# Attention pipeline reordering: each quad's four probability transposes run one body later on TensorE, with the ACT, Pool and DVE schedules, seam, drain and query wait moved to match

A Trainium2 kernel in raw Bass, reviewed for correctness before it was run.

## The reference

~~~python
import numpy as np
import jax
import jax.numpy as jnp
def _softmax(x, axis=-1):
    return jax.nn.softmax(x, axis=axis)
def _gelu(x):
    return jax.nn.gelu(x, approximate=True)
def _silu(x):
    return jax.nn.silu(x)
def _sigmoid(x):
    return jax.nn.sigmoid(x)
def _layernorm(x, axis=-1, eps=1e-5):
    m = jnp.mean(x, axis=axis, keepdims=True)
    v = jnp.var(x, axis=axis, keepdims=True)
    return (x - m) / jnp.sqrt(v + eps)
def _scatter_add(tgt, idx, src, axis=0):
    return tgt.at[idx].add(src)
def _segment_sum(src, seg, n):
    return jax.ops.segment_sum(src, seg, n)
kernel_name = 'mk_conv_preact_d1_conv_nchw128_cfd58e'
def setup_inputs(seed: int = 0):
    np.random.seed(seed)
    _w = jnp.asarray
    def _rec_inputs():
        import jax
        import jax.numpy as jnp
        _gk = jax.random.key(seed)
        x = -0.0003929 + 0.9999 * jax.random.normal(jax.random.fold_in(_gk, 1), (2, 128, 256, 256), jnp.float32)
        return x
    x = _rec_inputs()
    def _L0_conv_setup():
        import jax, jax.numpy as jnp
        import numpy as np
        BS = 4
        NH = 8
        DH = 32
        DIN = 128
        DOUT = 128
        H = 256
        W = 256
        B = 2
        key = jax.random.key(seed)
        k1, k2, k3 = jax.random.split(key, 3)
        x = jax.random.normal(k1, (B, DIN, H, W), jnp.float32)
        w_in = jax.random.normal(k2, (3 * NH * DH, DIN), jnp.float32) * 0.05
        b_in = jnp.full((3 * NH * DH,), 0.01, jnp.float32)
        w_out = jax.random.normal(k3, (DOUT, NH * DH), jnp.float32) * 0.05
        b_out = jnp.full((DOUT,), 0.01, jnp.float32)
        d = jnp.abs(jnp.arange(4 * BS, dtype=jnp.float32) - 2 * BS) ** 2.0
        vals = 1.0 / 16.0 * (d[:, None] + d[None, :]).reshape(-1)
        pce = jnp.tile(vals[None, :], (NH, 1)).astype(jnp.float32)
        return {'x': x, 'w_in': w_in, 'b_in': b_in, 'w_out': w_out, 'b_out': b_out, 'pce': pce}
    _L0_conv_all = _L0_conv_setup()
    _L0_conv_in = {k: v for k, v in _L0_conv_all.items() if k in ('w_in', 'b_in', 'w_out', 'b_out', 'pce', )}
    del _L0_conv_all
    return {
        "x": x,
        "L0_conv_w_in": _L0_conv_in["w_in"],
        "L0_conv_b_in": _L0_conv_in["b_in"],
        "L0_conv_w_out": _L0_conv_in["w_out"],
        "L0_conv_b_out": _L0_conv_in["b_out"],
        "L0_conv_pce": _L0_conv_in["pce"],
    }
def reference(x, L0_conv_w_in, L0_conv_b_in, L0_conv_w_out, L0_conv_b_out, L0_conv_pce):
    import jax
    import jax.numpy as jnp
    def _L0_conv_ref(x, w_in, b_in, w_out, b_out, pce):
        import jax, jax.numpy as jnp
        import numpy as np
        BS = 4
        NH = 8
        DH = 32
        DIN = 128
        DOUT = 128
        H = 256
        W = 256
        B = 2
        Bx, din, Hx, Wx = x.shape
        hb = Wx // BS
        vb = Hx // BS
        xt = jnp.swapaxes(x, 1, 3)
        xt = xt.reshape(Bx, hb, BS, vb, BS, din).transpose(0, 1, 3, 2, 4, 5)
        proj = xt @ w_in.T + b_in
        q = proj[..., :NH * DH]
        kv = proj[..., NH * DH:]
        kv = jnp.pad(kv, ((0, 0), (1, 1), (1, 1), (0, 0), (0, 0), (0, 0)))
        kv = jnp.concatenate((kv[:, :-2], kv[:, 1:-1], kv[:, 2:]), axis=3)
        kv = jnp.concatenate((kv[:, :, :-2], kv[:, :, 1:-1], kv[:, :, 2:]), axis=4)
        q = q.reshape(Bx, hb, vb, BS * BS, NH, DH).swapaxes(3, 4)
        k = kv[..., :NH * DH].reshape(Bx, hb, vb, 9 * BS * BS, NH, DH).swapaxes(3, 4)
        v = kv[..., NH * DH:].reshape(Bx, hb, vb, 9 * BS * BS, NH, DH).swapaxes(3, 4)
        a0 = jnp.arange(BS)
        a1 = jnp.arange(3 * BS)
        net = a1[None, :] + BS - a0[:, None]
        idx = (4 * BS * net)[:, None, :, None] + net[None, :, None, :]
        idx = idx.reshape(BS * BS, 9 * BS * BS)
        bias = pce[:, idx]
        ex = jnp.zeros((hb, 3 * BS), bool).at[0, :BS].set(True).at[-1, 2 * BS:].set(True)
        ey = jnp.zeros((vb, 3 * BS), bool).at[0, :BS].set(True).at[-1, 2 * BS:].set(True)
        blocked = ex[:, None, :, None] | ey[None, :, None, :]
        cut = jnp.where(blocked, jnp.inf, 0.0).reshape(hb, vb, 1, 1, 9 * BS * BS)
        amask = -(bias[None, None] + cut)
        scale = 1.0 / jnp.sqrt(jnp.float32(DH))
        scores = jnp.einsum('bhvnqd,bhvnkd->bhvnqk', q, k) * scale + amask
        attn = jax.nn.softmax(scores, axis=-1)
        out = jnp.einsum('bhvnqk,bhvnkd->bhvnqd', attn, v)
        out = out.swapaxes(3, 4).reshape(Bx, hb, vb, BS * BS, NH * DH)
        out = out @ w_out.T + b_out
        out = out.reshape(Bx, hb, vb, BS, BS, DOUT).swapaxes(2, 3).reshape(Bx, Wx, Hx, DOUT)
        return jnp.swapaxes(out, 1, 3)
    def _gn(v, G=32, eps=1e-5):
        B_, C_, H_, W_ = v.shape
        g = v.reshape(B_, G, C_ // G, H_, W_)
        m = jnp.mean(g, axis=(2, 3, 4), keepdims=True)
        s = jnp.var(g, axis=(2, 3, 4), keepdims=True)
        return ((g - m) / jnp.sqrt(s + eps)).reshape(v.shape)
    def _ln_c(v, eps=1e-6):
        m = jnp.mean(v, axis=1, keepdims=True)
        s = jnp.var(v, axis=1, keepdims=True)
        return (v - m) / jnp.sqrt(s + eps)
    def _ln_t(v, eps=1e-5):
        m = jnp.mean(v, axis=-1, keepdims=True)
        s = jnp.var(v, axis=-1, keepdims=True)
        return (v - m) / jnp.sqrt(s + eps)
    def _to_tokens(v):
        B_, C_, H_, W_ = v.shape
        return v.reshape(B_, C_, H_ * W_).transpose(0, 2, 1)
    def _from_tokens(t, like):
        B_, C_, H_, W_ = like.shape
        return t.transpose(0, 2, 1).reshape(B_, C_, H_, W_)
    x = x + _L0_conv_ref(_gn(x), L0_conv_w_in, L0_conv_b_in, L0_conv_w_out, L0_conv_b_out, L0_conv_pce)
    return x
_drawn_inputs = setup_inputs
def setup_inputs(seed=0):
    import zlib
    import numpy as np
    out = dict(_drawn_inputs(seed))
    spreads = {'L0_conv_b_in': (0.009999999776482582, 0.2), 'L0_conv_b_out': (0.009999999776482582, 0.2)}
    factors = {}
    for name, (base, spread) in spreads.items():
        noise = np.random.default_rng([zlib.crc32(name.encode()), seed]).standard_normal(out[name].shape)
        drawn = base * np.exp(spread * noise) if base else spread * noise
        out[name] = jnp.asarray(drawn.astype(out[name].dtype))
    for name, factor in factors.items():
        out[name] = (out[name] * factor).astype(out[name].dtype)
    return out
~~~

## The kernel before

This version passed the check below.

~~~python
from contextlib import ExitStack
import concourse.bass as bass
from concourse import mybir
from concourse.alu_op_type import AluOpType as ALU
BATCH, CH, HEIGHT, WIDTH = 2, 128, 256, 256
HEADS, HEAD_DIM, BLOCK = 8, 32, 4
GROUP_CH = 4
EPS = 1e-5
SCALE = HEAD_DIM ** -0.5
PARTS = 128
HG = 2
HPG = HEADS // HG
QB = BLOCK * BLOCK
WIN = 3 * BLOCK
STRIP = 2 * BLOCK
KROWS = STRIP + 2 * BLOCK
STRIPS = HEIGHT // STRIP
ALL_STRIPS = BATCH * STRIPS
QUADS = WIDTH // (4 * BLOCK)
STEPS = QUADS + 1
SPAN = 4 * BLOCK
PAD = 3 * BLOCK
XCOLS = STEPS * SPAN
BLOCKED = 1.0e30
BIG = 3.0e38
STAT_ROWS = 16
STAT_LOADS = HEIGHT // STAT_ROWS
STAT_PIECE = 512
STAT_PIECES = STAT_ROWS * WIDTH // STAT_PIECE
def build(nc, x, w_in_t, b_in_c, w_out_t, b_out_c, pce, ident_d, group_avg_d, head_mask_d, out):
    f32 = mybir.dt.float32
    ACT = mybir.ActivationFunctionType
    ctx = ExitStack()
    with ctx:
        def sb(name, shape):
            return ctx.enter_context(nc.sbuf_tensor(name, shape, f32))
        def pb(name):
            return ctx.enter_context(nc.psum_tensor(name, [PARTS, 512], f32))
        def sem(name):
            return ctx.enter_context(nc.semaphore(name))
        w_in = sb("w_in", [PARTS, 3 * HEADS * HEAD_DIM])
        w_out = sb("w_out", [PARTS, HG, CH])
        b_in = sb("b_in", [PARTS, 3 * HG])
        b_out = sb("b_out", [PARTS, 1])
        ident = sb("ident", [PARTS, PARTS])
        group_avg = sb("group_avg", [PARTS, PARTS])
        head_mask = sb("head_mask", [PARTS, HPG])
        stats = sb("stats", [PARTS, BATCH * STAT_LOADS * STAT_PIECES, 6])
        stat_in = sb("stat_in", [PARTS, 2, STAT_ROWS * WIDTH])
        moments = sb("moments", [PARTS, BATCH, 2])
        var_eps = sb("var_eps", [PARTS, BATCH])
        minus_half = sb("minus_half", [PARTS, BATCH])
        norm_all = sb("norm_all", [PARTS, BATCH, 2])
        norm_now = sb("norm_now", [PARTS, 2])
        bias_raw = sb("bias_raw", [PARTS, WIN, WIN])
        bias_all = sb("bias_all", [PARTS, 2, 2, 3, WIN, WIN])
        bias_now = sb("bias_now", [PARTS, 2, 3, WIN, WIN])
        x_strip = sb("x_strip", [PARTS, 2, KROWS, XCOLS])
        y_strip = sb("y_strip", [PARTS, STRIP, WIDTH])
        xh = sb("xh", [PARTS, 2, SPAN, KROWS])
        k_win = sb("k_win", [PARTS, 2, HG, 6 * BLOCK, KROWS])
        v_sb = sb("v_sb", [PARTS, 2, 2, HEADS * HEAD_DIM])
        q_lin = sb("q_lin", [PARTS, HG, 8 * QB])
        q_diag = sb("q_diag", [PARTS, 2, HG, 2, 4, HPG * QB])
        probs = sb("probs", [PARTS, 2, 4, 2, 4 * BLOCK, KROWS])
        minus_max = sb("minus_max", [PARTS, 2, 8])
        row_sum = sb("row_sum", [PARTS, 2, 8])
        inv_sum = sb("inv_sum", [PARTS, 2, 8])
        pt_sb = sb("pt_sb", [PARTS, 2, 4, 2, 2, PARTS])
        o_sb = sb("o_sb", [PARTS, HG, 8 * QB])
        k_bank, v_bank, q_bank, o_bank = pb("k_bank"), pb("v_bank"), pb("q_bank"), pb("o_bank")
        s_bank = [pb("s_bank0"), pb("s_bank1")]
        t_bank = [pb("t_bank0"), pb("t_bank1")]
        loaded_const = sem("loaded_const")
        bias_in = sem("bias_in")
        stat_loaded = [sem("stat_loaded0"), sem("stat_loaded1")]
        stat_read = [sem("stat_read0"), sem("stat_read1")]
        dve_step = sem("dve_step")
        avg_in, avg_out, var_ready, rstd_ready = sem("avg_in"), sem("avg_out"), sem("var_ready"), sem("rstd_ready")
        cleared_pool = sem("cleared_pool")
        x_loaded = sem("x_loaded")
        y_stored = sem("y_stored")
        xh_ready = sem("xh_ready")
        k_made, k_ready, k_carried = sem("k_made"), sem("k_ready"), sem("k_carried")
        q_made, q_biased, q_ready = sem("q_made"), sem("q_biased"), sem("q_ready")
        v_made, v_ready = sem("v_made"), sem("v_ready")
        s_made = sem("s_made")
        biased = sem("biased")
        exp_done = sem("exp_done")
        inverted = sem("inverted")
        normed = sem("normed")
        t_made = sem("t_made")
        pt_act, pt_dve = sem("pt_act"), sem("pt_dve")
        o_made, o_ready, y_made, y_ready = sem("o_made"), sem("o_ready"), sem("y_made"), sem("y_ready")
        N_CONST = 7
        N_BIAS = QB
        START = 1
        def at(n):
            return n + START
        def step_no(G, u):
            return G * STEPS + u
        def quad_no(G, t):
            return G * QUADS + t
        def over_strips(eng, prologue, body, seam, drain, last_strip=lambda: None):
            def quads(G):
                body(G, 0, 0)
                with eng.Fori(0, QUADS // 2 - 1) as k:
                    body(G, k * 2 + 1, 1)
                    body(G, k * 2 + 2, 0)
                body(G, QUADS - 1, 1)
            prologue(0)
            with eng.Fori(0, ALL_STRIPS - 1) as G:
                quads(G)
                seam(G)
            last_strip()
            quads(ALL_STRIPS - 1)
            drain(ALL_STRIPS - 1)
        def window(par, i, r):
            return probs[:, par, i, r, BLOCK * (i % 2):BLOCK * (i % 2) + WIN, BLOCK * r:BLOCK * r + WIN]
        first = lambda t: isinstance(t, int) and t == 0
        last = lambda t: isinstance(t, int) and t == QUADS - 1
        block = ctx.enter_context(nc.Block())
        @block.sync
        def _(sp):
            for produced in (x_loaded, y_stored):
                sp.sem_inc(produced, START)
            for dst, src in ((w_in[:], w_in_t), (w_out[:], w_out_t), (b_in[:], b_in_c), (b_out[:], b_out_c),
                             (ident[:], ident_d), (group_avg[:], group_avg_d), (head_mask[:], head_mask_d)):
                sp.dma_start(dst, src).then_inc(loaded_const, 16)
            for b in range(BATCH):
                with sp.Fori(0, STAT_LOADS // 2) as n:
                    for par in range(2):
                        sp.wait_ge(stat_read[par], at(n + b * STAT_LOADS // 2))
                        src = x[b, :, bass.ds((n * 2 + par) * STAT_ROWS, STAT_ROWS), :]
                        sp.dma_start(stat_in[:, par, :], src.rearrange("c h w -> c (h w)")).then_inc(stat_loaded[par], 16)
            def load(G, b, row0, rows, to_row):
                sp.wait_ge(x_loaded, at(G * 16))
                sp.dma_start(x_strip[:, bass.ds(G % 2, 1), to_row:to_row + rows, PAD:PAD + WIDTH]
                             .rearrange("c a h w -> c (a h) w"),
                             x[b, :, bass.ds(row0, rows), :]).then_inc(x_loaded, 16)
            def store(G, b, g):
                sp.wait_ge(y_ready, at(quad_no(G + 1, 0)))
                sp.dma_start(out[b, :, bass.ds(g * STRIP, STRIP), :].rearrange("c h w -> c (h w)"),
                             y_strip[:].rearrange("c h w -> c (h w)")).then_inc(y_stored, 16)
            sp.wait_ge(cleared_pool, 1)
            load(0, 0, 0, KROWS - BLOCK, BLOCK)
            for b in range(BATCH):
                base = b * STRIPS
                with sp.Fori(0, STRIPS - 2) as g:
                    sp.wait_ge(y_ready, at(quad_no(g + base, 0)))
                    load(g + (base + 1), b, g * STRIP + (STRIP - BLOCK), KROWS, 0)
                    store(g + base, b, g)
                sp.wait_ge(y_ready, at(quad_no(base + STRIPS - 2, 0)))
                load(base + STRIPS - 1, b, HEIGHT - KROWS + BLOCK, KROWS - BLOCK, 0)
                store(base + STRIPS - 2, b, STRIPS - 2)
                if b + 1 < BATCH:
                    sp.wait_ge(y_ready, at(quad_no(base + STRIPS - 1, 0)))
                    load(base + STRIPS, b + 1, 0, KROWS - BLOCK, BLOCK)
                store(base + STRIPS - 1, b, STRIPS - 1)
            sp.wait_ge(y_stored, at(16 * ALL_STRIPS))
        @block.tensor
        def _(pe):
            for made in (k_made, q_made, v_made, s_made, t_made, o_made, y_made):
                pe.sem_inc(made, START)
            pe.wait_ge(loaded_const, 16 * N_CONST)
            pe.wait_ge(avg_in, 1)
            nc.tensor.matmul(o_bank[:, 0:2 * BATCH], group_avg[:], moments[:].rearrange("p b m -> p (b m)"),
                             start=True, stop=True).then_inc(avg_out, 1)
            def project_k(G, u, par):
                pe.wait_ge(xh_ready, at(step_no(G, u) + 1))
                pe.wait_ge(k_ready, at(step_no(G, u)))
                for g in range(HG):
                    c0 = (HG + g) * PARTS
                    mm = nc.tensor.matmul(k_bank[:, g * 256:(g + 1) * 256], w_in[:, c0:c0 + PARTS],
                                          xh[:, par].rearrange("p w h -> p (w h)"), start=True, stop=True)
                mm.then_inc(k_made, 1)
            def project_q(G, u, par):
                pe.wait_ge(q_biased, at(step_no(G, u)))
                xq = xh[:, par, :, BLOCK:BLOCK + STRIP].rearrange("p w (r h) -> p r w h", h=BLOCK)
                for g in range(HG):
                    mm = nc.tensor.matmul(q_bank[:, g * 128:(g + 1) * 128], w_in[:, g * PARTS:(g + 1) * PARTS],
                                          xq, start=True, stop=True)
                mm.then_inc(q_made, 1)
            def project_v(G, u, par):
                pe.wait_ge(v_ready, at(step_no(G, u)))
                for c in range(2):
                    mm = nc.tensor.matmul(v_bank[:, c * 256:(c + 1) * 256],
                                          xh[:, par, c * 8:(c + 1) * 8, :].rearrange("p w h -> p (w h)"),
                                          w_in[:, 2 * HG * PARTS:], start=True, stop=True)
                mm.then_inc(v_made, 1)
            def scores(G, t, par, i):
                J = quad_no(G, t)
                if i == 0:
                    pe.wait_ge(k_ready, at(step_no(G, t) + 2))
                    pe.wait_ge(k_carried, at(step_no(G, t) + 1))
                    pe.wait_ge(q_ready, at(step_no(G, t) + 2))
                pe.wait_ge(biased, at(J * 8 if first(t) and i < 2 else J * 8 + 2 * (i - 1)))
                for r in range(2):
                    for g in range(HG):
                        mm = nc.tensor.matmul(
                            s_bank[i % 2][64 * g:64 * (g + 1), 144 * r:144 * (r + 1)],
                            q_diag[:, par, g, r, 3] if i == 0 else q_diag[:, 1 - par, g, r, i - 1],
                            k_win[:, par, g, BLOCK * i:BLOCK * i + WIN, BLOCK * r:BLOCK * r + WIN],
                            start=True, stop=True)
                mm.then_inc(s_made, 1)
            def transposes(G, t, par, i):
                J = quad_no(G, t)
                pe.wait_ge(normed, at(J * 8 + 2 * i + 2))
                pe.wait_ge(pt_act if i % 2 == 0 else pt_dve, at(J * 2 + i // 2))
                for r in range(2):
                    for slot in range(2):
                        half = 1 - slot if i < 2 else slot
                        mm = nc.tensor.transpose(t_bank[i % 2][:, (2 * r + slot) * 128:(2 * r + slot + 1) * 128],
                                                 probs[:, par, i, r, half * 8:(half + 1) * 8, :].rearrange("p w h -> p (w h)"),
                                                 ident[:])
                mm.then_inc(t_made, 1)
            def weigh_v(G, t, par):
                J = quad_no(G, t)
                pe.wait_ge(pt_act, at(J * 2 + 2))
                pe.wait_ge(pt_dve, at(J * 2 + 2))
                pe.wait_ge(v_ready, at(step_no(G, t) + 2))
                pe.wait_ge(y_ready, at(J))
                for g in range(HG):
                    for v, i0, i1, slot in ((v_sb[:, 1 - par, 0], 0, 4, 0), (v_sb[:, par, 1], 0, 2, 1),
                                            (v_sb[:, 1 - par, 1], 2, 4, 1)):
                        for h in range(HPG):
                            c0 = (g * HPG + h) * QB
                            p = pt_sb[:, par, i0:i1, :, slot, c0:c0 + QB].rearrange("p i r q -> p r i q")
                            o = o_bank[32 * h:32 * (h + 1), g * 128:(g + 1) * 128].rearrange("p (r i q) -> p r i q", r=2, i=4)
                            mm = nc.tensor.matmul(
                                o[:, :, i0:i1, :],
                                v[:, (g * HPG + h) * HEAD_DIM:(g * HPG + h + 1) * HEAD_DIM], p,
                                start=slot == 0, stop=i0 == 2)
                mm.then_inc(o_made, 1)
            def project_out(G, t, par):
                pe.wait_ge(o_ready, at(quad_no(G, t) + 1))
                for g in range(HG):
                    o = o_sb[:, g].rearrange("p (r iw h) -> p r h iw", r=2, h=BLOCK)
                    mm = nc.tensor.matmul(o_bank[:, 256:384], w_out[:, g], o, start=g == 0, stop=g == HG - 1)
                mm.then_inc(y_made, 1)
            def prologue(G):
                for u in range(2):
                    project_k(G, u, u)
                    project_q(G, u, u)
                project_v(G, 0, 0)
            def body(G, t, par):
                scores(G, t, par, 0)
                if not first(t):
                    transposes(G, t - 1, 1 - par, 2)
                scores(G, t, par, 1)
                if not last(t):
                    project_k(G, t + 2, par)
                if not first(t):
                    transposes(G, t - 1, 1 - par, 3)
                if not last(t):
                    project_q(G, t + 2, par)
                if not first(t):
                    weigh_v(G, t - 1, 1 - par)
                scores(G, t, par, 2)
                transposes(G, t, par, 0)
                scores(G, t, par, 3)
                transposes(G, t, par, 1)
                project_v(G, t + 1, 1 - par)
                if not first(t):
                    project_out(G, t - 1, 1 - par)
            def seam(G):
                t, par = QUADS - 1, 1
                transposes(G, t, par, 2)
                project_k(G + 1, 0, 0)
                transposes(G, t, par, 3)
                project_q(G + 1, 0, 0)
                weigh_v(G, t, par)
                project_k(G + 1, 1, 1)
                project_q(G + 1, 1, 1)
                project_v(G + 1, 0, 0)
                project_out(G, t, par)
            def drain(G):
                transposes(G, QUADS - 1, 1, 2)
                transposes(G, QUADS - 1, 1, 3)
                weigh_v(G, QUADS - 1, 1)
                project_out(G, QUADS - 1, 1)
            over_strips(pe, prologue, body, seam, drain)
        @block.scalar
        def _(act):
            for q in range(QB):
                ww, hh = q // BLOCK, q % BLOCK
                src = bass.AP(pce.tensor, 16 * (BLOCK - ww) + (BLOCK - hh), [[256, HEADS], [16, WIN], [1, WIN]])
                act.dma_start(bias_raw[q::QB], src).then_inc(bias_in, 16)
            act.wait_ge(loaded_const, 16 * N_CONST)
            for produced in (k_ready, q_biased, exp_done, pt_act, o_ready):
                act.sem_inc(produced, START)
            def keep_k(G, u, par):
                U = step_no(G, u)
                act.wait_ge(k_made, at(U + 1))
                if isinstance(u, int) and u < 2:
                    act.wait_ge(s_made, at(G * (4 * QUADS)))
                    act.wait_ge(k_carried, at(G * STEPS))
                else:
                    act.wait_ge(s_made, at(4 * (quad_no(G, u) - 2)))
                    act.wait_ge(k_carried, at(U - 1))
                for g in range(HG):
                    ins = nc.scalar.activation(
                        k_win[:, 1 - par, g, 2 * BLOCK:, :].rearrange("p w h -> p (w h)"),
                        k_bank[:, g * 256:(g + 1) * 256],
                        ACT.Identity, bias=b_in[:, HG + g:HG + g + 1])
                ins.then_inc(k_ready, 1)
            def bias_q(G, u):
                act.wait_ge(q_made, at(step_no(G, u) + 1))
                act.wait_ge(q_ready, at(step_no(G, u)))
                for g in range(HG):
                    ins = nc.scalar.activation(q_lin[:, g], q_bank[:, g * 128:(g + 1) * 128],
                                               ACT.Identity, bias=b_in[:, g:g + 1])
                ins.then_inc(q_biased, 1)
            def exps(G, t, par, i):
                J = quad_no(G, t)
                for r in range(2):
                    n = 2 * i + r
                    act.wait_ge(biased, at(J * 8 + n + 1))
                    w = window(par, i, r)
                    nc.scalar.activation(w, w, ACT.Exp, bias=minus_max[:, par, n:n + 1], scale=-1.0,
                                         accum_out=row_sum[:, par, n:n + 1]).then_inc(exp_done, 1)
            def keep_pt(G, t, par, i):
                act.wait_ge(t_made, at(quad_no(G, t) * 4 + i + 1))
                nc.scalar.activation(pt_sb[:, par, i].rearrange("p r s c -> p (r s c)"), t_bank[i % 2][:],
                                     ACT.Identity).then_inc(pt_act, 1)
            def keep_o(G, t):
                J = quad_no(G, t)
                act.wait_ge(o_made, at(J + 1))
                act.wait_ge(y_made, at(J))
                for g in range(HG):
                    ins = nc.scalar.activation(o_sb[:, g], o_bank[:, g * 128:(g + 1) * 128], ACT.Identity,
                                               bias=b_in[:, 2 * HG + g:2 * HG + g + 1])
                ins.then_inc(o_ready, 1)
            def prologue(G):
                for u in range(2):
                    keep_k(G, u, u)
                    bias_q(G, u)
            def body(G, t, par):
                exps(G, t, par, 0)
                if not first(t):
                    keep_pt(G, t - 1, 1 - par, 2)
                exps(G, t, par, 1)
                if not last(t):
                    keep_k(G, t + 2, par)
                    bias_q(G, t + 2)
                if not first(t):
                    keep_o(G, t - 1)
                exps(G, t, par, 2)
                keep_pt(G, t, par, 0)
                exps(G, t, par, 3)
            def seam(G):
                t, par = QUADS - 1, 1
                keep_pt(G, t, par, 2)
                keep_k(G + 1, 0, 0)
                bias_q(G + 1, 0)
                keep_o(G, t)
                keep_k(G + 1, 1, 1)
                bias_q(G + 1, 1)
            def drain(G):
                keep_pt(G, QUADS - 1, 1, 2)
                keep_o(G, QUADS - 1)
            over_strips(act, prologue, body, seam, drain)
        @block.gpsimd
        def _(pool):
            nc.gpsimd.memset(x_strip[:], 0.0).then_inc(cleared_pool, 1)
            nc.gpsimd.memset(minus_half[:], -0.5).then_inc(cleared_pool, 1)
            pool.wait_ge(cleared_pool, 2)
            pool.wait_ge(var_ready, 1)
            nc.gpsimd.tensor_tensor(norm_all[:, :, 1], var_eps[:], minus_half[:], ALU.pow).then_inc(rstd_ready, 1)
            for produced in (q_ready, normed):
                pool.sem_inc(produced, START)
            def spread_q(G, u, par):
                U = step_no(G, u)
                pool.wait_ge(q_biased, at(U + 1))
                if isinstance(u, int) and u < 2:
                    pool.wait_ge(s_made, at(G * (4 * QUADS)))
                else:
                    pool.wait_ge(s_made, at(4 * (quad_no(G, u) - 2) + 1))
                for g in range(HG):
                    ins = nc.gpsimd.tensor_tensor(
                        q_diag[:, par, g].rearrange("p r i (h q) -> p h (r i) q", h=HPG),
                        q_lin[:, g].rearrange("p (b q) -> p b q", q=QB).unsqueeze(1).to_broadcast([PARTS, HPG, 8, QB]),
                        head_mask[:].unsqueeze(2).unsqueeze(3).to_broadcast([PARTS, HPG, 8, QB]), ALU.mult)
                ins.then_inc(q_ready, 1)
            def norms(G, t, par, i):
                pool.wait_ge(inverted, at(quad_no(G, t) * 4 + i + 1))
                for r in range(2):
                    n = 2 * i + r
                    w = window(par, i, r)
                    nc.gpsimd.tensor_tensor(w, w, inv_sum[:, par, n:n + 1].unsqueeze(2).to_broadcast([PARTS, WIN, WIN]),
                                            ALU.mult).then_inc(normed, 1)
            def prologue(G):
                for u in range(2):
                    spread_q(G, u, u)
            def body(G, t, par):
                norms(G, t, par, 0)
                norms(G, t, par, 1)
                if not last(t):
                    spread_q(G, t + 2, par)
                norms(G, t, par, 2)
                norms(G, t, par, 3)
            over_strips(pool, prologue, body, lambda G: prologue(G + 1), lambda G: None)
        @block.vector
        def _(dve):
            chain = [0]
            def then(ins):
                chain[0] += 1
                ins.then_inc(dve_step, 1)
                dve.wait_ge(dve_step, chain[0])
            for produced in (stat_read[0], stat_read[1], xh_ready, k_carried, v_ready, biased, inverted, pt_dve, y_ready):
                dve.sem_inc(produced, START)
            nc.vector.memset(probs[:], 0.0)
            for b in range(BATCH):
                with dve.Fori(0, STAT_LOADS // 2) as n:
                    for par in range(2):
                        dve.wait_ge(stat_loaded[par], (n + (b * STAT_LOADS // 2 + 1)) * 16)
                        for k in range(STAT_PIECES):
                            piece = (n * 2 + (b * STAT_LOADS + par)) * STAT_PIECES + k
                            ins = nc.vector.bn_stats(
                                stats[:, bass.ds(piece, 1), :].rearrange("p a s -> p (a s)"),
                                stat_in[:, par, k * STAT_PIECE:(k + 1) * STAT_PIECE])
                        ins.then_inc(stat_read[par], 1)
            then(nc.vector.memset(var_eps[:], 0.0))
            for b in range(BATCH):
                n = STAT_LOADS * STAT_PIECES
                then(nc.vector.bn_aggr(moments[:, b, :], stats[:, b * n:(b + 1) * n, :].rearrange("p a s -> p (a s)")))
            then(nc.vector.tensor_tensor(var_eps[:], moments[:, :, 0], moments[:, :, 0], ALU.mult))
            nc.vector.tensor_tensor(moments[:, :, 1], moments[:, :, 1], var_eps[:], ALU.add).then_inc(avg_in, 1)
            dve.wait_ge(avg_out, 1)
            avg = o_bank[:, 0:2 * BATCH].rearrange("p (b m) -> p b m", m=2)
            then(nc.vector.tensor_copy(norm_all[:, :, 0], avg[:, :, 0]))
            then(nc.vector.tensor_tensor(var_eps[:], norm_all[:, :, 0], norm_all[:, :, 0], ALU.mult))
            then(nc.vector.tensor_tensor(var_eps[:], avg[:, :, 1], var_eps[:], ALU.subtract))
            nc.vector.tensor_scalar(var_eps[:], var_eps[:], EPS, None, ALU.add).then_inc(var_ready, 1)
            dve.wait_ge(bias_in, 16 * N_BIAS)
            for row in range(2):
                for blocked in range(2):
                    variant = 1 - blocked if row == 0 else blocked
                    for col in range(3):
                        then(nc.vector.tensor_copy(bias_all[:, row, variant, col], bias_raw[:]))
                    tables = bias_all[:, row, variant]
                    edge = tables[:, 0, 0:BLOCK, :]
                    then(nc.vector.tensor_scalar(edge, edge, BLOCKED, None, ALU.add))
                    edge = tables[:, 2, WIN - BLOCK:, :]
                    then(nc.vector.tensor_scalar(edge, edge, BLOCKED, None, ALU.add))
                    if blocked:
                        rows = slice(0, BLOCK) if row == 0 else slice(WIN - BLOCK, WIN)
                        edge = tables[:, :, :, rows].rearrange("p c w h -> p (c w) h")
                        then(nc.vector.tensor_scalar(edge, edge, BLOCKED, None, ALU.add))
            dve.wait_ge(rstd_ready, 1)
            dve.wait_ge(loaded_const, 16 * N_CONST)
            before = chain[0]
            columns_due = dve.alloc_register("columns_due")
            dve.reg_mov(columns_due, 1 + START)
            def normalise(G, u, par):
                U = step_no(G, u)
                if isinstance(u, int) and u < 2:
                    dve.wait_ge(x_loaded, at(G * 16 + 16))
                    dve.wait_ge(v_made, at(G * STEPS))
                else:
                    dve.wait_ge(v_made, at(U - 1))
                src = x_strip[:, bass.ds(G % 2, 1), :, bass.ds(u * SPAN, SPAN)].rearrange("p a h w -> p w (a h)")
                nc.vector.tensor_scalar(xh[:, par], src, norm_now[:, 0:1], norm_now[:, 1:2],
                                        ALU.subtract, ALU.mult).then_inc(xh_ready, 1)
            def carry_k(G, u, par):
                if isinstance(u, int) and u < 2:
                    dve.wait_ge(s_made, at(G * (4 * QUADS)))
                else:
                    dve.wait_ge(s_made, at(4 * (quad_no(G, u) - 1)))
                dve.wait_ge(k_ready, at(step_no(G, u) + 1))
                nc.vector.tensor_copy(k_win[:, par, :, 0:2 * BLOCK, :],
                                      k_win[:, 1 - par, :, 4 * BLOCK:, :]).then_inc(k_carried, 1)
            def keep_v(G, u, par):
                dve.wait_ge(v_made, at(step_no(G, u) + 1))
                if isinstance(u, int) and u < 2:
                    dve.wait_ge(o_made, at(quad_no(G, 0)))
                else:
                    dve.wait_ge(o_made, at(quad_no(G, u) - 1))
                nc.vector.tensor_copy(v_sb[:, par].rearrange("p c n -> p (c n)"), v_bank[:]).then_inc(v_ready, 1)
            def add_bias(G, t, par, i):
                J = quad_no(G, t)
                if i == 0:
                    dve.wait_ge(t_made, at(J * 4 if first(t) else J * 4 - 4))
                if isinstance(J, int):
                    dve.wait_ge(s_made, at(J * 4 + i + 1))
                else:
                    dve.wait_ge(s_made, columns_due)
                    dve.reg_add(columns_due, columns_due, 1)
                col = 0 if first(t) and i == 0 else 2 if last(t) and i == 3 else 1
                for r in range(2):
                    n = 2 * i + r
                    nc.vector.tensor_tensor_reduce(
                        out=window(par, i, r),
                        in0=s_bank[i % 2][:, 144 * r:144 * (r + 1)].rearrange("p (w h) -> p w h", h=WIN),
                        in1=bias_now[:, r, col], scale=1.0, scalar=BIG, op0=ALU.add, op1=ALU.min,
                        accum_out=minus_max[:, par, n:n + 1]).then_inc(biased, 1)
            def invert(G, t, par, i):
                dve.wait_ge(exp_done, at(quad_no(G, t) * 8 + 2 * i + 2))
                nc.vector.reciprocal(inv_sum[:, par, 2 * i:2 * i + 2],
                                     row_sum[:, par, 2 * i:2 * i + 2]).then_inc(inverted, 1)
            def keep_pt(G, t, par, i):
                dve.wait_ge(t_made, at(quad_no(G, t) * 4 + i + 1))
                nc.vector.tensor_copy(pt_sb[:, par, i].rearrange("p r s c -> p (r s c)"),
                                      t_bank[i % 2][:]).then_inc(pt_dve, 1)
            def residual(G, t):
                dve.wait_ge(y_made, at(quad_no(G, t) + 1))
                x_in = x_strip[:, bass.ds(G % 2, 1), BLOCK:BLOCK + STRIP, bass.ds(t * SPAN + PAD, SPAN)]
                nc.vector.scalar_tensor_tensor(
                    out=y_strip[:, :, bass.ds(t * SPAN, SPAN)],
                    in0=o_bank[:, 256:384].rearrange("p (h w) -> p h w", w=SPAN), scalar=b_out[:],
                    in1=x_in.rearrange("p a h w -> p (a h) w"), op0=ALU.add, op1=ALU.add).then_inc(y_ready, 1)
            def tables(G):
                g = G % STRIPS
                dve.wait_ge(biased, at(G * (8 * QUADS)))
                dve.wait_ge(xh_ready, at(G * STEPS))
                nc.vector.tensor_copy(norm_now[:], norm_all[:, bass.ds(G // STRIPS, 1), :].rearrange(
                    "p a s -> p (a s)")).then_inc(dve_step, 1)
                for row, variant in ((0, (g + (STRIPS - 1)) // STRIPS), (1, (g + 1) // STRIPS)):
                    nc.vector.tensor_copy(
                        bias_now[:, row].rearrange("p c h w -> p (c h w)"),
                        bias_all[:, row, bass.ds(variant, 1)].rearrange("p a c h w -> p (a c h w)")).then_inc(dve_step, 1)
                dve.wait_ge(dve_step, G * 3 + (before + 3))
            def prologue(G):
                tables(G)
                normalise(G, 0, 0)
                normalise(G, 1, 1)
                carry_k(G, 0, 0)
                carry_k(G, 1, 1)
                keep_v(G, 0, 0)
            def body(G, t, par):
                if not last(t):
                    normalise(G, t + 2, par)
                add_bias(G, t, par, 0)
                if not first(t):
                    invert(G, t - 1, 1 - par, 3)
                add_bias(G, t, par, 1)
                invert(G, t, par, 0)
                if not first(t):
                    keep_pt(G, t - 1, 1 - par, 3)
                add_bias(G, t, par, 2)
                invert(G, t, par, 1)
                add_bias(G, t, par, 3)
                if not last(t):
                    carry_k(G, t + 2, par)
                invert(G, t, par, 2)
                keep_pt(G, t, par, 1)
                if first(t):
                    dve.wait_ge(y_stored, at(G * 16))
                keep_v(G, t + 1, 1 - par)
                if not first(t):
                    residual(G, t - 1)
            def seam(G):
                t, par = QUADS - 1, 1
                tables(G + 1)
                normalise(G + 1, 0, 0)
                normalise(G + 1, 1, 1)
                invert(G, t, par, 3)
                carry_k(G + 1, 0, 0)
                keep_pt(G, t, par, 3)
                carry_k(G + 1, 1, 1)
                keep_v(G + 1, 0, 0)
                residual(G, t)
            def last_strip():
                dve.reg_mov(columns_due, at(4 * quad_no(ALL_STRIPS - 1, 1) + 1))
            def drain(G):
                invert(G, QUADS - 1, 1, 3)
                keep_pt(G, QUADS - 1, 1, 3)
                residual(G, QUADS - 1)
            over_strips(dve, prologue, body, seam, drain, last_strip)
def kernel(x, L0_conv_w_in, L0_conv_b_in, L0_conv_w_out, L0_conv_b_out, L0_conv_pce):
    import numpy as np
    import concourse.bacc as bacc
    from concourse.bass_utils import run_bass_kernel_spmd
    x, w_in, b_in, w_out, b_out, pce = (
        np.asarray(a) for a in (x, L0_conv_w_in, L0_conv_b_in, L0_conv_w_out, L0_conv_b_out, L0_conv_pce))
    head_of = np.arange(PARTS) // HEAD_DIM
    group_of = np.arange(PARTS) // GROUP_CH
    arrays = {
        "x_d": np.ascontiguousarray(x),
        "w_in_d": np.ascontiguousarray(w_in.T),
        "b_in_d": np.ascontiguousarray(b_in.reshape(-1, PARTS).T),
        "w_out_d": np.ascontiguousarray(w_out.T.reshape(HG, PARTS, CH).transpose(1, 0, 2)),
        "b_out_d": np.ascontiguousarray(b_out.reshape(CH, 1)),
        "pce_d": np.ascontiguousarray(pce),
        "ident_d": np.eye(PARTS, dtype=np.float32),
        "group_avg_d": (group_of[:, None] == group_of[None, :]).astype(np.float32) / GROUP_CH,
        "head_mask_d": np.where(head_of[:, None] == np.arange(HPG)[None, :], np.float32(-SCALE), np.float32(0)),
    }
    nc = bacc.Bacc("TRN2", target_bir_lowering=False, num_devices=1)
    aps = {n: nc.dram_tensor(n, a.shape, mybir.dt.float32, kind="ExternalInput").ap() for n, a in arrays.items()}
    out = nc.dram_tensor("out_d", x.shape, mybir.dt.float32, kind="ExternalOutput").ap()
    build(nc, aps["x_d"], aps["w_in_d"], aps["b_in_d"], aps["w_out_d"], aps["b_out_d"], aps["pce_d"],
          aps["ident_d"], aps["group_avg_d"], aps["head_mask_d"], out)
    r = run_bass_kernel_spmd(nc, [arrays], core_ids=[0])
    return r.results[0]["out_d"]
~~~

## The change

The change lengthens the software pipeline. A quad's scores are issued in its own body, and all four of its transposes run in the next body, so TensorE does not stand waiting for exponentials and normalisation of the quad it has just scored. The PSUM evacuations, the last normalisation of each quad and the strip seam and drain move on the other engines to match. The query wait is split so that the first score column waits only for the query step it reads, and the other three wait for the following step.

~~~diff
--- before.py
+++ after.py
@@ -192,9 +192,10 @@
                 J = quad_no(G, t)
                 if i == 0:
                     pe.wait_ge(k_ready, at(step_no(G, t) + 2))
                     pe.wait_ge(k_carried, at(step_no(G, t) + 1))
-                    pe.wait_ge(q_ready, at(step_no(G, t) + 2))
+                if i <= 1:
+                    pe.wait_ge(q_ready, at(step_no(G, t) + 1 + i))
                 pe.wait_ge(biased, at(J * 8 if first(t) and i < 2 else J * 8 + 2 * (i - 1)))
                 for r in range(2):
                     for g in range(HG):
                         mm = nc.tensor.matmul(
@@ -245,39 +246,40 @@
                 project_v(G, 0, 0)
             def body(G, t, par):
                 scores(G, t, par, 0)
                 if not first(t):
+                    transposes(G, t - 1, 1 - par, 0)
+                    transposes(G, t - 1, 1 - par, 1)
+                scores(G, t, par, 1)
+                if not first(t):
                     transposes(G, t - 1, 1 - par, 2)
-                scores(G, t, par, 1)
+                    transposes(G, t - 1, 1 - par, 3)
                 if not last(t):
                     project_k(G, t + 2, par)
-                if not first(t):
-                    transposes(G, t - 1, 1 - par, 3)
-                if not last(t):
                     project_q(G, t + 2, par)
+                scores(G, t, par, 2)
                 if not first(t):
                     weigh_v(G, t - 1, 1 - par)
-                scores(G, t, par, 2)
-                transposes(G, t, par, 0)
                 scores(G, t, par, 3)
-                transposes(G, t, par, 1)
                 project_v(G, t + 1, 1 - par)
                 if not first(t):
                     project_out(G, t - 1, 1 - par)
             def seam(G):
                 t, par = QUADS - 1, 1
+                transposes(G, t, par, 0)
+                transposes(G, t, par, 1)
+                project_k(G + 1, 0, 0)
+                project_q(G + 1, 0, 0)
                 transposes(G, t, par, 2)
-                project_k(G + 1, 0, 0)
                 transposes(G, t, par, 3)
-                project_q(G + 1, 0, 0)
-                weigh_v(G, t, par)
                 project_k(G + 1, 1, 1)
                 project_q(G + 1, 1, 1)
+                weigh_v(G, t, par)
                 project_v(G + 1, 0, 0)
                 project_out(G, t, par)
             def drain(G):
-                transposes(G, QUADS - 1, 1, 2)
-                transposes(G, QUADS - 1, 1, 3)
+                for i in range(4):
+                    transposes(G, QUADS - 1, 1, i)
                 weigh_v(G, QUADS - 1, 1)
                 project_out(G, QUADS - 1, 1)
             over_strips(pe, prologue, body, seam, drain)
         @block.scalar
@@ -337,27 +339,30 @@
                     bias_q(G, u)
             def body(G, t, par):
                 exps(G, t, par, 0)
                 if not first(t):
+                    keep_pt(G, t - 1, 1 - par, 0)
+                exps(G, t, par, 1)
+                if not first(t):
                     keep_pt(G, t - 1, 1 - par, 2)
-                exps(G, t, par, 1)
                 if not last(t):
                     keep_k(G, t + 2, par)
                     bias_q(G, t + 2)
+                exps(G, t, par, 2)
                 if not first(t):
                     keep_o(G, t - 1)
-                exps(G, t, par, 2)
-                keep_pt(G, t, par, 0)
                 exps(G, t, par, 3)
             def seam(G):
                 t, par = QUADS - 1, 1
-                keep_pt(G, t, par, 2)
+                keep_pt(G, t, par, 0)
                 keep_k(G + 1, 0, 0)
                 bias_q(G + 1, 0)
-                keep_o(G, t)
+                keep_pt(G, t, par, 2)
                 keep_k(G + 1, 1, 1)
                 bias_q(G + 1, 1)
+                keep_o(G, t)
             def drain(G):
+                keep_pt(G, QUADS - 1, 1, 0)
                 keep_pt(G, QUADS - 1, 1, 2)
                 keep_o(G, QUADS - 1)
             over_strips(act, prologue, body, seam, drain)
         @block.gpsimd
@@ -392,15 +397,19 @@
             def prologue(G):
                 for u in range(2):
                     spread_q(G, u, u)
             def body(G, t, par):
+                if not first(t):
+                    norms(G, t - 1, 1 - par, 3)
                 norms(G, t, par, 0)
-                norms(G, t, par, 1)
                 if not last(t):
                     spread_q(G, t + 2, par)
+                norms(G, t, par, 1)
                 norms(G, t, par, 2)
-                norms(G, t, par, 3)
-            over_strips(pool, prologue, body, lambda G: prologue(G + 1), lambda G: None)
+            def seam(G):
+                norms(G, QUADS - 1, 1, 3)
+                prologue(G + 1)
+            over_strips(pool, prologue, body, seam, lambda G: norms(G, QUADS - 1, 1, 3))
         @block.vector
         def _(dve):
             chain = [0]
             def then(ins):
@@ -532,8 +541,9 @@
                     normalise(G, t + 2, par)
                 add_bias(G, t, par, 0)
                 if not first(t):
                     invert(G, t - 1, 1 - par, 3)
+                    keep_pt(G, t - 1, 1 - par, 1)
                 add_bias(G, t, par, 1)
                 invert(G, t, par, 0)
                 if not first(t):
                     keep_pt(G, t - 1, 1 - par, 3)
@@ -542,20 +552,20 @@
                 add_bias(G, t, par, 3)
                 if not last(t):
                     carry_k(G, t + 2, par)
                 invert(G, t, par, 2)
-                keep_pt(G, t, par, 1)
                 if first(t):
                     dve.wait_ge(y_stored, at(G * 16))
                 keep_v(G, t + 1, 1 - par)
                 if not first(t):
                     residual(G, t - 1)
             def seam(G):
                 t, par = QUADS - 1, 1
+                invert(G, t, par, 3)
+                keep_pt(G, t, par, 1)
                 tables(G + 1)
                 normalise(G + 1, 0, 0)
                 normalise(G + 1, 1, 1)
-                invert(G, t, par, 3)
                 carry_k(G + 1, 0, 0)
                 keep_pt(G, t, par, 3)
                 carry_k(G + 1, 1, 1)
                 keep_v(G + 1, 0, 0)
@@ -563,8 +573,9 @@
             def last_strip():
                 dve.reg_mov(columns_due, at(4 * quad_no(ALL_STRIPS - 1, 1) + 1))
             def drain(G):
                 invert(G, QUADS - 1, 1, 3)
+                keep_pt(G, QUADS - 1, 1, 1)
                 keep_pt(G, QUADS - 1, 1, 3)
                 residual(G, QUADS - 1)
             over_strips(dve, prologue, body, seam, drain, last_strip)
 def kernel(x, L0_conv_w_in, L0_conv_b_in, L0_conv_w_out, L0_conv_b_out, L0_conv_pce):
~~~

## The check

The check is the build for the chip, then a run in the instruction-level simulator with its race detector on. The run must end, and the outputs must be finite and agree with the reference within bounds. The ways it can end:

A. it passes
B. a data race: two accesses to the same memory (SBUF, PSUM or DRAM) that nothing orders, a PSUM bank conflict among them
C. a semaphore race: a wait that different increments can meet, or an increment or clear that is not ordered with a wait and can change what the wait sees
D. deadlock or hang: instructions wait on each other for ever, whether the build finds the cycle, the simulator stops, or the run times out
E. NaN or inf turns up in an output or on the way
F. wrong values: finite, but they differ from the reference by more than the check allows
G. a read of memory that was never written or still holds another tile's data, or an access out of bounds
H. the build refuses the kernel: no space, an operand or instruction that the hardware rules do not allow, or a check of the builder such as low-precision accumulation
I. the chip stops the program with an error

## The review, before the run

The main risks are a cycle among the five instruction streams and a reuse distance that the extra lag makes too short.

**Steady-state waits, body t (quad J).**
- TensorE: `scores(0)` needs `add_bias(t-1,2)`, `keep_k(t+1)`, `carry_k(t)` and `spread_q(t)`, all from earlier bodies.
- `transposes(t-1,0)` and `(t-1,1)` need norms 0 and 1 and evacuations of quad t-2. All of these were issued in body t-1.
- `transposes(t-1,2)` needs `keep_pt(t-1,0)`. ACT issues that after `exps(t,0)`, which needs only `scores(t,0)`.
- `transposes(t-1,3)` needs `keep_pt(t-1,1)` and `norms(t-1,3)`. DVE issues `invert(t-1,3)` and that copy right after `add_bias(t,0)`, and Pool puts the norm first in its body.
- `weigh_v(t-1)` now precedes `scores(3)`. It needs ACT's `keep_pt(t-1,2)`, which follows `exps(t,1)`, and DVE's `keep_pt(t-1,3)`, which precedes `add_bias(t,2)`. Neither needs `scores(t,3)`.
- `spread_q(t+2)` waits for `bias_q(t+2)`, whose matmul follows `transposes(t-1,3)`. Pool has already issued that norm.

No cycle results.

**Seam and drain.** DVE runs `invert(15,3)` and `keep_pt(15,1)` before `normalise(G+1,0)`. TensorE runs transposes 0 and 1 before `project_k(G+1,0,0)`, so both sides agree. `carry_k(G+1,0,0)` needs `keep_k(0)`, which needs only `keep_pt(15,0)` ahead of it. `bias_q(G+1,1)` needs `spread_q(G+1,0)`, which follows `norms(15,3)`. The final drain has all four transposes, two copies on each of ACT and DVE, and the last norm.

**Counts.** Per quad, `t_made` still rises by 4, `normed` by 8, and `pt_act` and `pt_dve` by 2 each, in index order. Pool's `norms(t-1,3)` precedes `norms(t,0)`, so `normed >= at(J*8+2i+2)` keeps its meaning. The order of `add_bias` calls is unchanged, so `columns_due` stays right.

**probs, minus_max, row_sum, inv_sum.** Each has two parities. `add_bias(t,0)` waits for `t_made` at `J * 4 - 4`, meaning `transposes(t-2,3)`, now in TensorE body t-1. On a first quad it waits for `J * 4`, which the seam supplies. That wait carries the norms of t-2 with it, so the later `invert(t,i)` may overwrite `inv_sum`. `invert(t-2,3)` precedes it on DVE and has waited for the exponentials.

**pt_sb.** `keep_pt(J)` follows `transposes(J)` in body J+1. `weigh_v(J-2)` was issued in body J-1, earlier in the same TensorE stream.

**PSUM.** `t_bank[0]` is guarded by `pt_act` and `t_bank[1]` by `pt_dve`, one evacuation per reuse. `s_bank` keeps its `biased` waits. `o_bank` stays serial through `o_made`, `o_ready`, `y_made` and `y_ready`. The Trainium skill's PSUM page says concurrent access by different engines to one bank and quadrant is an error; no pair is left unordered.

**Split query wait, the place deserving least trust.** Column 0 reads `q_diag[:, par, g, r, 3]`, which is step t, so `q_ready >= at(step+1)` covers it. Columns 1–3 read the other parity, step t+1, and column 1 waits for `step+2`. `spread_q(t+2)` waits for `s_made` at `4t+1`, after the last read of step t. That score waited for `spread_q(t)`, so Pool's overwrite of its own earlier output is also ordered. Across strips, `s_made` at `G*64` covers both buffers.

**Other buffers.** `k_win`, `v_sb`, `xh`, `q_lin`, `o_sb` and `x_strip` keep waits that still name the last reader. `tables` still waits for `biased` and `xh_ready` before overwriting its operands.

**Numerics and build.** Arithmetic, shapes and initial memsets are unchanged. TensorE gains one wait expression per quad, so register pressure is a slight risk.

Chances: A 91%, B 3%, C 1%, D 2%, E 0.5%, F 1%, G 0.5%, H 1%, I 0%.

Forecast: A

## The result

The version passed the check.

## Which parts matter

Each of these was run through the same check:

- the change without its part at lines 196 to 262 (from `pe.wait_ge(q_ready, at(step_no(G, t) + 2))`) of the kernel before: failed with a data race ("PsumBankConflict: PSUM bank conflict (core 0): Activation READ(t_bank0) and the earlier PE WRITE(t_bank0) both use PSUM bank 6, partitions 0-31, and nothing orders them: the earlier instruction is PE instruction #1001 and engine Activation is only synchronized with PE instructions through #989. Two engines may not access one 2048-byte PSUM bank within the same 32-partition quadrant at the same time, reads included and whether or not their bytes overlap (here partitions 0-127 on PE and 0-127 on Activation): the bank is one single-ported RAM per partition ")
- the change without its part at lines 268 to 279 (from `transposes(G, t, par, 2)`) of the kernel before: deadlocked ("DeadlockException: Deadlock detected! / simulate(): machine quiescent with 15 timeline(s) still parked — deadlock: /   core 0 I-1565: parked on SemWait { wait: SyncWait { sync_type: semaphore, id: 128, ant_name: Some("t_made"), wait_mode: sem_ge_reg, wait_value: None, wait_reg: Some("Activation_tmp_1562") }, receive_overhead_ns: 8 }")
- the change without its part at lines 341 to 349 (from `keep_pt(G, t - 1, 1 - par, 2)`) of the kernel before: failed with a data race ("RaceCondition: Single-core race (core 0) / WRITE(pt_sb) without proper synchronization with prior op WRITE(pt_sb) which is Activation instruction #271, but this WRITE is only synchronized with Activation instructions through #268. / Prior Instruction I-1585 : ACT Activation wait:S[t_made]>=R[Activation_tmp_1582] out=[dt.float32@pt_sb_set+2048:[[4096, 128], [1, 512]]] in=[dt.float32@t_bank0_set:[[512, 128], [1, 512]], 0, 1, 0] func=ActivationFunctionType.Identity  update:S[pt_act]++1")

## Why

A property that the change keeps, and that each left-out run breaks, is that each `transposes(i)` call and its `keep_pt(i)` are still issued exactly once per quad, in index order, on every engine that counts them. Body, seam and drain all use the same lag.

**PSUM banks t_bank0 and t_bank1.** `transposes` waits for `pt_act if i % 2 == 0 else pt_dve` at `J * 2 + i // 2`, so a bank is rewritten only after the evacuation before it. This works only while every index appears once.

The first left-out run shows it. With the old TensorE body, quad 15's columns 0 and 1 are transposed in the body and again in the new seam. The repeat asks for the same `pt_act` value, already met, so it writes while ACT may read.

Counting TensorE matmuls and transposes from 1:
- The mean matmul and prologue end at 11.
- Body 0 adds 30 and bodies 1 to 14 add 64 each, which gives 937.
- In the old body 15, `scores(3)` ends at 989 and `project_out` at 997.
- The seam's repeated `transposes(15,0)` is 998 to 1001.

The report names #1001 and #989. ACT has seen `scores(15,3)` through `exps(15,3)`, and nothing later.

**Seam and drain.** With the new body and the old seam, quad 15's columns 0 and 1 are never transposed. At the first seam TensorE's first call is `transposes(15,2)`, which needs `pt_act` at 32 and finds 31. ACT's first call is `keep_pt(G, t, par, 0)`, which needs `t_made` at 62 and finds 61. TensorE waits for ACT's evacuation and ACT waits for TensorE's transpose. The printed park on `t_made` fits, although its register value is not printed.

**pt_sb.** With the old ACT body, `keep_pt(15,0)` is issued in the body, and the new seam issues it again. The repeat's `t_made` wait is already met, so two ACT writes to the same bytes are unordered. Counting ACT's 16 `dma_start` calls, the prologue's 8, then 13, then 14 times 16, body 15 starts after 261. The first `keep_pt(15,0)` is then #271, the instruction named. Its output offset 2048 is parity 1, column 0. In the full change, `weigh_v` waits for two counts per quad from `pt_act` and from `pt_dve`, and precedes the next writer of that parity through TensorE's order.

**Orders that avoid a cycle.**
- Pool issues `norms(G, t - 1, 1 - par, 3)` before `spread_q(G, t + 2, par)`. With `spread_q` first in Pool's body it would hang: `spread_q` waits for `project_q`, which TensorE issues after `transposes(t-1,3)`, which needs that norm. Not run.
- DVE's seam puts `keep_pt(G, t, par, 1)` before `normalise(G + 1, 0, 0)`, and TensorE issues `transposes(G, t, par, 1)` before `project_k(G + 1, 0, 0)`. Swapping TensorE's pair would leave it waiting for `xh_ready` while DVE waits for `t_made`. Not run.

**Query wait.** `at(step_no(G, t) + 1 + i)` gives column 0 the spread of step t, the buffer it reads, and column 1 the spread of step t+1. Columns 2 and 3 follow in TensorE's order. Keeping `+ 1` for column 1 would let it read a buffer not yet refilled on a strip's first quad. On later quads `transposes(t-1,1)` comes first on TensorE and waits for `norms(t-1,1)`, which Pool issues after that spread. Not run.

**Reuse of probs.** `add_bias(t,0)` waits for `J * 4 - 4`, which is all of quad t-2, whose last transposes are in TensorE's body t-1, as before. On a first quad it waits for `J * 4`, which the seam supplies.

The runs do not isolate the query wait, which was left out only together with TensorE's body. No printed run leaves out the Pool, DVE or ACT seam parts. Whether the reordering saves time is not shown.

## On a chip

The pass says nothing about speed on a chip, since no timing is shown. It also leaves open how close the chip's `Exp` comes to the reference: the Trainium skill's page "ScalarE: Activation LUTs" describes it as a table-driven cubic that is not fp32-exact. The PSUM and buffer orderings rest on the semaphores and each engine's program order in the code, not on simulated timing.

## The review in hindsight

The forecast was right. The deciding step was to follow the one-body lag through the seam and drain and then count: "`t_made` still rises by 4, `normed` by 8, and `pt_act` and `pt_dve` by 2 each, in index order." That is the property that the three left-out runs destroy, twice by issuing an index of quad 15 a second time and once by never issuing it.

The line on `t_bank`, "one evacuation per reuse", depends on that same count, and the review had made it.

The cycle hunt also held. It placed Pool's `norms(t-1,3)` ahead of `spread_q(t+2)`, and the seam's transposes 0 and 1 ahead of `project_k(G+1,0,0)`. The split query wait was named as the least trusted place and was closed by matching each column to the buffer it reads. No run isolates that wait, so there it stands on the code alone.

## What to carry to other kernels

When work moves one trip later in a software pipeline, check that each index is issued exactly once across body, seam and drain on every engine that takes part. A wait with an absolute count does not protect against a repeated call, because the repeat finds its count already met: here that gave a PSUM bank conflict and a write-after-write race. A call that is missing from the seam on one engine can leave producer and consumer one count short of each other, which here was a deadlock; elsewhere a later increment may meet the count instead and hide the missing call.
